# A change to a kernel

A Trainium2 kernel in raw Bass. Each change is traced through the code before it is run; then its result is given, and at the end why.

## The inputs

The reference program's inputs, by name, type and shape:

~~~text
x: float32 [8, 128, 256]
ctx_512: float32 [8, 128, 64]
L0_attn_in_proj_w: float32 [1024, 256]
L0_attn_conv_w: float32 [512, 4]
L0_attn_x_proj_w: float32 [160, 512]
L0_attn_dt_proj_w: float32 [512, 128]
L0_attn_dt_proj_b: float32 [512]
L0_attn_A_log: float32 [512, 16]
L0_attn_D: float32 [512]
L0_attn_out_proj_w: float32 [256, 512]
L0_xattn_Wq: float32 [2048, 256]
L0_xattn_w_kc_q: float32 [16, 128, 192]
L0_xattn_w_kc_kv: float32 [16, 128, 64]
L0_xattn_W_qr: float32 [16, 192, 64]
L0_xattn_W_kr: float32 [16, 64, 64]
L0_xattn_Wo: float32 [256, 2048]
L0_ffn_w_up: float32 [512, 256]
L0_ffn_w_down: float32 [256, 512]
~~~

## The kernel

This version passes the check below. Parts that the changes do not touch are left out, as marked.

~~~python
from contextlib import ExitStack
import numpy as np
import concourse.bass as bass
from concourse import mybir
F32 = mybir.dt.float32
BF16 = mybir.dt.bfloat16
ALU = mybir.AluOpType
ACT = mybir.ActivationFunctionType
AX = mybir.AxisListType
P = 128
T = 8
DM = 256
DI = 512
NST = 16
CONV = 4
RANK = 128
NH = 16
DQ = 192
HQ = DQ // 2
DC = 64
FF = 512
TOK = T * P
KM = DM // P
CI = DI // P
SG = 8
SN = NST // SG
NA = 4
RING = 4
G = 4
HG = NH // G
QC = HG * HQ // P
LN_EPS = 1e-5
Q_EPS = 1e-5
QB = 127.0
ROUND = 1.5 * 2.0 ** 23
# ... lines 36 to 38 left out
def need(eng, sem, count):
    if isinstance(count, int) and count <= 0:
        return
    eng.wait_ge(sem, count)
def decoder_layer(nc, x_fm, x_rows, wx, wz, conv_w, w_xp, w_dt, b_dt, a_log, d_skip, w_out,
                  w_q, w_kcq, w_qr, w_kr, w_kckv, w_o, ctx_kv, w_up, w_dn,
                  ident_c, rope_q, rope_kv, had, out, zs_dram, ud_dram, x1_dram):
    with ExitStack() as stack:
        def sb(name, shape, dt=F32):
            return stack.enter_context(nc.sbuf_tensor(name, shape, dt))
        def sem(name):
            return stack.enter_context(nc.semaphore(name))
        ps = stack.enter_context(nc.psum_tensor("ps", [P, 8, 512], F32))
        Mw = sb("Mw", [P, KM, 2, NH * HQ])
        Nw = sb("Nw", [P, G, 2, 4, P])
        Pw = sb("Pw", [P, NH // 2, DM])
        ident = sb("ident", [P, P])
        identb = sb("identb", [P, P], BF16)
        ones = sb("ones", [P, P])
        wupq = sb("wupq", [P, KM, FF], BF16)
        wdnq = sb("wdnq", [P, FF // P, DM], BF16)
        kv_eo = sb("kv_eo", [P, T, 2, P])
        kv_rows = sb("kv_rows", [P, T, DC])
        x1T = sb("x1T", [P, KM, TOK])
        w_out_s = sb("w_out_s", [P, CI, DM])
        reg_a = sb("reg_a", [P, 9216])
        reg_b = sb("reg_b", [P, 12288])
        reg_c = sb("reg_c", [P, 8192])
        diag = sb("diag", [P, RING, SN, P])
        yT = sb("yT", [P, CI, P])
        x_t = sb("x_t", [P, DM])
        zs_t = sb("zs_t", [P, DI])
        ud_t = sb("ud_t", [P, DI])
        x1 = sb("x1", [P, DM])
        bc = sb("bc", [P, T, 2 * NST])
        convw_s = sb("convw_s", [P, CI, CONV])
        bdt_s = sb("bdt_s", [P, CI])
        dsk_s = sb("dsk_s", [P, CI])
        rkv_s = sb("rkv_s", [P, 2, DC])
        small = sb("small", [P, 64])
        fsum, wsc, rws = small[:, 0:2], small[:, 2:4], small[:, 4:6]
# ... lines 80 to 83 left out
        sums = small[:, 28:36].rearrange("p (b h) -> p b h", b=2)
        rsum = small[:, 36:40]
        qmax, qinv, qsc, deq = small[:, 40:41], small[:, 41:42], small[:, 42:43], small[:, 43:44]
        qmax2, qinv2, qsc2, deq2 = small[:, 44:45], small[:, 45:46], small[:, 46:47], small[:, 47:48]
        stats2, aggr2 = small[:, 48:54], small[:, 54:56]
        veps2, rstd2 = small[:, 56:57], small[:, 57:58]
        shift = small[:, 58:62]
        wq_s = reg_a[:, 0:4096].rearrange("p (h m) -> p h m", h=NH)
        kcq_s = reg_a[:, 4096:7168].rearrange("p (h q) -> p h q", h=NH)
        wqr_s = reg_a[0:DC, 0:3072]
        wkr_s = reg_a[0:DC, 3072:4096]
        wo_s = reg_a[:, 4096:8192].rearrange("p (h m) -> p h m", h=NH)
        kckv_s = reg_a[:, 8192:9216]
        U = reg_b[:, 0:4096].rearrange("p (c n) -> p c n", c=CI)
        E = reg_b[:, 4096:8192].rearrange("p (c n) -> p c n", c=CI)
        RX = reg_b[:, 8192:12288].rearrange("p (c n) -> p c n", c=CI)
        xT = reg_c[:, 0:2048].rearrange("p (k n) -> p k n", k=KM)
        wx_s = reg_c[:, 2048:3072].rearrange("p (k n) -> p k n", k=KM)
        wz_s = reg_c[:, 3072:4096].rearrange("p (k n) -> p k n", k=KM)
        dtr = reg_c[:, 4096:5120]
        wxp_s = reg_c[:, 5120:5760].rearrange("p (c n) -> p c n", c=CI)
        zs_st = reg_c[:, 6144:8192].rearrange("p (b n) -> p b n", b=2)
        wdt_s = zs_t[:, :]
        diag_d = ud_t[:, :].rearrange("p (c n) -> p c n", c=CI)
        squares = [x1T[:, 0, :], x1T[:, 1, :]] + [
            Pw[:, 4 * i:4 * i + 4, :].rearrange("p a m -> p (a m)") for i in range(2)]
        ud_st = Nw[:, :, :, :, :].rearrange("p g a c n -> p (g a c n)").rearrange(
            "p (c t n) -> p c t n", c=CI, t=T)
        kv_flat = kv_eo[:, :, :, :].rearrange("p t e n -> p (t e n)")
        wup_raw, wdn_raw = kv_flat[:, 0:1024], kv_flat[:, 1024:2048]
        kvdup = diag[:, :, :, :].rearrange("p a n m -> p (a n) m")
        ctx_s = yT[:, :, :].rearrange("p c n -> p (c n)").rearrange("p (t d) -> p t d", t=T)
        Abc = reg_a[:, 0:NST * DI].rearrange("p (n d) -> p n d", n=NST)
        H = reg_b[:, 0:NST * DI].rearrange("p (n d) -> p n d", n=NST)
        dA = reg_b[:, 8192:12288].rearrange("p (b n d) -> p b n d", b=RING, n=SN)
        delta_r = reg_c[:, 0:4096].rearrange("p (t d) -> p t d", t=T)
        du_r = reg_c[:, 4096:8192].rearrange("p (t d) -> p t d", t=T)
        ropeq_s = reg_a[:, 0:1536].rearrange("p (w a c n) -> p w a c n", w=2, a=2, c=QC)
        had_s = reg_a[:, 1536:1536 + P]
        off = [0]
        def carve(n):
            off[0] += n
            return reg_b[:, off[0] - n:off[0]]
# ... lines 127 to 132 left out
        ctxn = carve(512).rearrange("p (b h n) -> p b h n", b=2, h=HG)
        ctxT = carve(1024).rearrange("p (i n) -> p i n", i=NH // 2)
        x1r = carve(256)
        xpre2 = carve(256)
        x2 = carve(256)
        x2T = carve(256).rearrange("p (k n) -> p k n", k=KM)
        qf = carve(512)
        hr = carve(512)
        hT = carve(512).rearrange("p (k n) -> p k n", k=FF // P)
        x3 = carve(256)
        xh = carve(256)
        qb16 = carve(256).bitcast(BF16)
        qT16 = carve(256).bitcast(BF16).rearrange("p (k n) -> p k n", k=FF // P)
        names = ("xT wx wz small1 xp a1 a2 a3 ffw ctx consts wout abc0 abc1 abc2 abc3").split()
        ld = {n: sem("ld_" + n) for n in names}
        pe_job = sem("pe_job")
        act_free = sem("act_free")
        dve_free = sem("dve_free")
        tap3 = sem("tap3"); conv_s = sem("conv_s"); silu_s = sem("silu_s");
        abs_s = sem("abs_s"); exp_s = sem("exp_s")
        soft_s = sem("soft_s"); sqr_s = sem("sqr_s"); delta_s = sem("delta_s"); du_s = sem("du_s"); diagd_s = sem("diagd_s")
        z_out = [sem(f"z_out{i}") for i in range(2)]; ud_out = sem("ud_out")
        kvp = sem("kvp"); kv_ready = sem("kv_ready"); kv_done = sem("kv_done")
        nzero = sem("nzero"); kvzero = sem("kvzero"); cst = sem("cst")
        ffs = sem("ffs"); ffq = sem("ffq"); nw_s = sem("nw_s"); pw_s = sem("pw_s"); mw_s = sem("mw_s")
        abc_s = sem("abc_s"); bc_s = sem("bc_s"); tok_s = sem("tok_s")
        dve_passed = sem("dve_passed"); pool_passed = sem("pool_passed"); act_passed = sem("act_passed")
        arg_s = sem("arg_s"); da_s = sem("da_s"); dah_s = sem("dah_s"); h_s = sem("h_s")
        diag_s = sem("diag_s"); y_s = sem("y_s"); st_x = sem("st_x"); st_z = sem("st_z"); st_u = sem("st_u")
        y1_s = sem("y1_s"); y2_s = sem("y2_s"); yTm = sem("yTm"); yTe = sem("yTe")
        op_s = sem("op_s"); ln1 = sem("ln1"); rs1 = sem("rs1"); x1_s = sem("x1_s")
        x1Tm = sem("x1Tm"); x1Te = sem("x1Te"); x1_out = sem("x1_out")
        ld_rope = sem("ld_rope"); ld_had = sem("ld_had")
# ... lines 166 to 170 left out
        t7m = sem("t7m"); t7e = sem("t7e"); t8m = sem("t8m"); relu_s = sem("relu_s"); sq_s = sem("sq_s")
        t9m = sem("t9m"); t9e = sem("t9e"); t10m = sem("t10m"); q2c = sem("q2c"); q2_s = sem("q2_s")
        t11m = sem("t11m"); t11e = sem("t11e"); t12m = sem("t12m"); ln3 = sem("ln3"); rs3 = sem("rs3")
        x3_s = sem("x3_s"); out_s = sem("out_s"); deq_s = sem("deq_s"); lev_s = sem("lev_s"); lev2_s = sem("lev2_s"); xh_s = sem("xh_s")
        def row(kind, *cs):
            return [(kind, c) for c in cs]
        def turns(*cs):
            return [(kind, c) for c in cs for kind in ("TDELTA", "TDU")]
        jobs = row("X", *range(CI)) + row("Z", *range(T // 2)) + row("FF", 0) + row("DTR", 0)
        jobs += row("DT", *range(CI)) + row("M", *range(NH // 2)) + row("BC", 0) + row("UD", *range(CI))
        jobs += row("KV", 0) + turns(0, 1) + row("N", *range(QC)) + turns(2, 3) + row("P", 0, 1)
        by_act = ("Z", "DTR", "KV", "P", "TDELTA", "TDU", "UD")
        pos = {job: j for j, job in enumerate(jobs)}
        freed = {}
        tally = {"act": 0, "dve": 0}
        for kind, c in jobs:
            who = "act" if kind in by_act else "dve"
            tally[who] += 1
            freed[(kind, c)] = (who, tally[who])
        def pair(job):
            return ps[:, 2 * (pos[job] % 4):2 * (pos[job] % 4) + 2, :]
        def flat(job):
            return pair(job).rearrange("p a n -> p (a n)")
        block = stack.enter_context(nc.Block())
        @block.sync
        def _(sp):
            sp.dma_start(xT, x_fm).then_inc(ld["xT"], 16)
            sp.dma_start(wx_s, wx).then_inc(ld["wx"], 16)
            sp.dma_start(convw_s[:, :, :], conv_w).then_inc(ld["small1"], 16)
            sp.dma_start(bdt_s[:, :], b_dt).then_inc(ld["small1"], 16)
            sp.dma_start(dsk_s[:, :], d_skip).then_inc(ld["small1"], 16)
            sp.dma_start(wz_s, wz).then_inc(ld["wz"], 16)
            sp.dma_start(ident[:, :], ident_c).then_inc(ld["consts"], 16)
            sp.dma_start(wxp_s, w_xp).then_inc(ld["xp"], 16)
            sp.dma_start(wdt_s, w_dt).then_inc(ld["xp"], 16)
            sp.dma_start(ctx_s, ctx_kv).then_inc(ld["ctx"], 16)
            sp.dma_start(rkv_s[:, :, :], rope_kv).then_inc(ld["ctx"], 16)
            sp.dma_start(wup_raw, w_up).then_inc(ld["ffw"], 16)
            sp.dma_start(wdn_raw, w_dn).then_inc(ld["ffw"], 16)
            sp.dma_start(wq_s, w_q).then_inc(ld["a1"], 16)
            sp.dma_start(kcq_s, w_kcq).then_inc(ld["a1"], 16)
            sp.dma_start(w_out_s[:, :, :], w_out).then_inc(ld["wout"], 16)
            for p in range(T // 2):
                sp.wait_ge(act_free, freed[("Z", p)][1])
                sp.dma_start(zs_dram[2 * p:2 * p + 2].rearrange("t b d -> b t d"),
                             zs_st[:, p % 2, :].rearrange("p (t d) -> p t d", t=2)).then_inc(z_out[p % 2], 16)
            sp.wait_ge(pe_job, pos[("M", NH // 2 - 1)] + 1)
            sp.dma_start(wqr_s, w_qr).then_inc(ld["a2"], 16)
            sp.dma_start(wkr_s, w_kr).then_inc(ld["a2"], 16)
            sp.dma_start(wo_s, w_o).then_inc(ld["a3"], 16)
            sp.dma_start(kckv_s, w_kckv).then_inc(ld["a3"], 16)
            for c in range(CI):
                sp.wait_ge(act_free, freed[("UD", c)][1])
                sp.dma_start(ud_dram[:, :, c * P:(c + 1) * P].rearrange("t b d -> b t d"),
                             ud_st[:, c]).then_inc(ud_out, 16)
            for g in range(NST // NA):
                sp.wait_ge(pe_job, pos[("N", QC - 1) if g < 2 else ("P", 1)] + 1)
                sp.dma_start(Abc[:, g * NA:(g + 1) * NA, :],
                             a_log[g * NA:(g + 1) * NA].rearrange("n d -> (n d)").partition_broadcast(P)
                             ).then_inc(ld[f"abc{g}"], 16)
            for o in z_out:
                sp.wait_ge(o, 16 * (T // 4))
            sp.wait_ge(ud_out, 16 * CI)
            def stage(t):
                need(sp, y_s, SG * t)
                sp.dma_start(ud_t[:, :], ud_dram[t]).then_inc(st_u, 16)
                need(sp, yTm, t)
                sp.dma_start(zs_t[:, :], zs_dram[t]).then_inc(st_z, 16)
                need(sp, op_s, t)
                sp.dma_start(x_t[:, :], x_rows[t]).then_inc(st_x, 16)
            def store_x1(t):
                sp.wait_ge(x1_s, t + 1)
                sp.dma_start(x1_dram[t], x1[:, :]).then_inc(x1_out, 16)
            stage(0)
            with sp.Fori(1, T) as t:
                stage(t)
                store_x1(t - 1)
            sp.wait_ge(arg_s, SG * (T - 1))
            sp.dma_start(reg_a[:, 0:1536], rope_q).then_inc(ld_rope, 16)
            sp.dma_start(had_s, had).then_inc(ld_had, 16)
            store_x1(T - 1)
            sp.wait_ge(x1_out, 16 * T)
            def stage_x1(t):
                need(sp, ln2, 4 * t - 3)
                if isinstance(t, int) and t == 0:
                    sp.wait_ge(xa_s, 1)
                sp.dma_start(x1r, x1_dram[t]).then_inc(st_x1, 16)
            def store(t):
                sp.wait_ge(x3_s, t + 1)
                sp.dma_start(out[t], x3).then_inc(out_s, 16)
# ... lines 261 to 267 left out
        def _(pe):
            def mm(o, l, r, start=True, stop=True):
                return pe.matmul(o, l, r, start=start, stop=stop)
            waited = set()
            def once(s, n):
                if (s.name, n) not in waited:
                    waited.add((s.name, n))
                    pe.wait_ge(s, n)
            for j, job in enumerate(jobs):
                kind, c = job
                if j >= 4:
                    who, n = freed[jobs[j - 4]]
                    pe.wait_ge(act_free if who == "act" else dve_free, n)
                o = pair(job)
                of = flat(job)
                if kind == "X":
                    once(ld["xT"], 16)
                    once(ld["wx"], 16)
                    for half in range(2):
                        for k in range(KM):
                            last = mm(o[:, half, :], wx_s[:, k, c * P:(c + 1) * P],
                                      xT[:, k, half * 512:(half + 1) * 512], k == 0, k == KM - 1)
                elif kind == "Z":
                    once(ld["wz"], 16)
                    for i in range(2):
                        t = 2 * c + i
                        for k in range(KM):
                            last = mm(o[:, i, :], xT[:, k, t * P:(t + 1) * P], wz_s[:, k, :],
                                      k == 0, k == KM - 1)
                elif kind == "BC":
                    for t in range(T):
                        for k in range(CI):
                            last = mm(of[:, t * 32:(t + 1) * 32], U[:, k, t * P:(t + 1) * P],
                                      wxp_s[:, k, RANK:RANK + 2 * NST], k == 0, k == CI - 1)
                elif kind == "DTR":
                    pe.wait_ge(silu_s, CI)
                    once(ld["xp"], 32)
                    for half in range(2):
                        for k in range(CI):
                            last = mm(o[:, half, :], wxp_s[:, k, 0:RANK],
                                      U[:, k, half * 512:(half + 1) * 512], k == 0, k == CI - 1)
                elif kind == "DT":
                    once(act_free, freed[("DTR", 0)][1])
                    for half in range(2):
                        last = mm(o[:, half, :], wdt_s[:, c * P:(c + 1) * P],
                                  dtr[:, half * 512:(half + 1) * 512])
                elif kind == "M":
                    once(ld["a1"], 32)
                    for i in range(2):
                        h = 2 * c + i
                        for k in range(KM):
                            last = mm(o[:, i, k * DQ:(k + 1) * DQ], wq_s[:, h, k * P:(k + 1) * P],
                                      kcq_s[:, h, :])
                elif kind == "FF":
                    pe.wait_ge(ffs, 2)
                    pe.wait_ge(cst, 2)
                    last = mm(of[:, 0:2], ones[:, :], fsum)
                elif kind == "UD":
                    once(diagd_s, CI)
                    for t in range(T):
                        last = mm(of[:, t * P:(t + 1) * P], U[:, c, t * P:(t + 1) * P], diag_d[:, c, :])
                elif kind in ("TDELTA", "TDU"):
                    once(ld["consts"], 16)
                    s, src = {"TDELTA": (delta_s, RX), "TDU": (du_s, E)}[kind]
                    pe.wait_ge(s, c + 1)
                    for t in range(T):
                        last = pe.transpose(of[:, t * P:(t + 1) * P], src[:, c, t * P:(t + 1) * P],
                                            ident[:, :])
                elif kind == "N":
                    once(ld["a2"], 32)
                    for g in range(G):
                        for ab in range(2):
                            i = 2 * g + ab
                            col = ab * NH * HQ + (QC * g + c) * P
                            last = mm(of[:, i * P:(i + 1) * P], wqr_s[:, col:col + P],
                                      wkr_s[:, (HG * g + c) * DC:(HG * g + c + 2) * DC])
                elif kind == "P":
                    once(ld["a3"], 32)
                    for i in range(4):
                        for e in range(2):
                            h = 2 * (4 * c + i) + e
                            last = mm(of[e * DC:(e + 1) * DC, i * DM:(i + 1) * DM],
                                      kckv_s[:, h * DC:(h + 1) * DC], wo_s[:, h, :])
                elif kind == "KV":
                    pe.wait_ge(kv_ready, 2)
                    for t in range(T):
                        last = pe.transpose(of[:, t * P:(t + 1) * P], kvdup[:, t, :], ident[:, :])
                last.then_inc(pe_job, 1)
            for job in jobs[-4:]:
                who, n = freed[job]
                pe.wait_ge(act_free if who == "act" else dve_free, n)
            pe.wait_ge(ld["wout"], 16)
            Y = ps[:, 4, :]
            def state_sum(t, g):
                if g == 0:
                    need(pe, y2_s, t)
                pe.wait_ge(diag_s, SG * t + g + 1)
                pe.wait_ge(h_s, SG * t + g + 1)
                for n in range(SN):
                    last = mm(Y, diag[:, g % RING, n, :], H[:, g * SN + n, :],
                              g == 0 and n == 0, False)
                if g == SG - 1:
                    pe.wait_ge(st_u, 16 * (t + 1))
                    last = mm(Y, ident[:, :], ud_t[:, :], False, True)
                last.then_inc(y_s, 1)
            def turn_y(t):
                pe.wait_ge(y2_s, t + 1)
                for c in range(CI):
                    last = pe.transpose(ps[:, 5, c * P:(c + 1) * P], zs_t[:, c * P:(c + 1) * P], ident[:, :])
                last.then_inc(yTm, 1)
            def out_proj(t):
                pe.wait_ge(st_x, 16 * (t + 1))
                need(pe, x1_s, t)
                mm(ps[:, 6, 0:DM], ident[:, :], x_t[:, :], True, False)
                pe.wait_ge(yTe, t + 1)
                for c in range(CI):
                    last = mm(ps[:, 6, 0:DM], yT[:, c, :], w_out_s[:, c, :], False, c == CI - 1)
                last.then_inc(op_s, 1)
            def turn_x1(t):
                pe.wait_ge(x1_s, t + 1)
                for k in range(KM):
                    last = pe.transpose(ps[:, 7, k * P:(k + 1) * P], x1[:, k * P:(k + 1) * P], ident[:, :])
                last.then_inc(x1Tm, 1)
            for g in range(SG):
                state_sum(0, g)
            with pe.Fori(1, T) as t:
                turn_y(t - 1)
                for g in range(SG):
                    state_sum(t, g)
                    if g == 2:
                        out_proj(t - 1)
                    elif g == 5:
                        turn_x1(t - 1)
            def project(t, g):
                k = G * t + g
                if g == 0:
                    pe.wait_ge(x1Te, t + 1)
                need(pe, ropem, k)
                for ab in range(2):
                    for c in range(QC):
                        col = (QC * g + c) * P
                        for kk in range(KM):
                            last = mm(ps[:, ab, c * P:(c + 1) * P], Mw[:, kk, ab, col:col + P],
                                      x1T[:, kk, bass.ts(t, P)], kk == 0, kk == KM - 1)
                last.then_inc(xa_s, 1)
            def to_latent(k, g):
                pe.wait_ge(radd, k + 1)
                need(pe, qev, k)
                for i in range(2):
                    parts = [(ab, i + c, 2 * i + c) for ab in range(2) for c in range(2)]
                    for n, (ab, c, tile) in enumerate(parts):
                        last = mm(ps[:, 2, i * P:(i + 1) * P], Nw[:, g, ab, tile, :], rq[:, g % 2, ab, c, :],
                                  n == 0, n == 3)
                last.then_inc(qmm, 1)
            def scores(k, t, g):
                pe.wait_ge(qev, k + 1)
                need(pe, pexp, k)
                for i in range(2):
                    last = mm(ps[:, 3, i * 256:(i + 1) * 256], qk[:, g % 2, i, :],
                              kv_eo[:, bass.ds(t, 1), :, :].rearrange("p t e n -> p (t e n)"))
                last.then_inc(smm, 1)
            def turn_prob(k, g):
                pe.wait_ge(pexp, k + 1)
                need(pe, pte, k)
                for h in range(HG):
                    last = pe.transpose(ps[:, 4, h * P:(h + 1) * P], prob[:, g % 2, h, :], ident[:, :])
                last.then_inc(ptm, 1)
            def context(k, t, g):
                pe.wait_ge(pte, k + 1)
                need(pe, nrm, k)
                for h in range(HG):
                    last = mm(ps[:, 5, h * DC:(h + 1) * DC], probT[:, g % 2, h, :],
                              kv_rows[:, bass.ds(t, 1), :].rearrange("p t d -> p (t d)"))
                last.then_inc(cxm, 1)
            def turn_ctx(k, g):
                pe.wait_ge(nrm, k + 1)
                need(pe, cte, k)
                for i in range(2):
                    last = pe.transpose(ps[:, 7, i * P:(i + 1) * P],
                                        ctxn[:, g % 2, 2 * i:2 * i + 2, :].rearrange("p h d -> p (h d)"),
                                        ident[:, :])
                last.then_inc(ctm, 1)
            tail = ps[:, 6, :]
            tail16 = tail.bitcast(BF16)
            def merge_heads(t):
                pe.wait_ge(cte, G * t + G)
                need(pe, ln3, 4 * t - 3)
                for i in range(NH // 2):
                    last = mm(tail[:, 0:DM], ctxT[:, i, :], Pw[:, i, :], i == 0, i == NH // 2 - 1)
                last.then_inc(om, 1)
# ... lines 458 to 500 left out
            def slots(t, proj, merge, ff, lag=True, scan_end=False):
                for g in range(G):
                    k = G * t + g
                    places = [{1: 7, 2: 8}, {0: 9, 3: 10}, {2: 11, 3: 12}, {2: 5, 4: 6}][g]
                    def ffn_at(place):
                        if place in places and (merge if g == 3 else ff):
                            ffn(t - 1 if g == 3 else t - 2, places[place])
# ... lines 508 to 529 left out
                    if merge and g == 2:
                        merge_heads(t - 1)
            pe.wait_ge(cst, 3)
            slots(0, True, False, False, lag=False, scan_end=True)
            pe.wait_ge(ld_had, 16)
# ... lines 535 to 540 left out
        def _(act):
            def take(job):
                act.wait_ge(pe_job, pos[job] + 1)
            act.wait_ge(ld["small1"], 48)
            for c in range(CI):
                take(("X", c))
                act.activation(U[:, c, :], flat(("X", c)), ACT.Copy,
                               scale=convw_s[:, c, CONV - 1:CONV]).then_inc(tap3, 1)
            for c in range(CI):
                act.wait_ge(dve_free, freed[("X", c)][1])
                act.activation(U[:, c, :], U[:, c, :], ACT.Silu).then_inc(silu_s, 1)
            for p in range(T // 2):
                take(("Z", p))
                if p >= 2:
                    act.wait_ge(z_out[p % 2], 16)
                act.activation(zs_st[:, p % 2, :], flat(("Z", p)), ACT.Silu).then_inc(act_free, 1)
            take(("DTR", 0))
            act.activation(dtr, flat(("DTR", 0)), ACT.Copy).then_inc(act_free, 1)
            for c in range(CI):
                take(("DT", c))
                act.activation(E[:, c, :], flat(("DT", c)), ACT.Abs, bias=bdt_s[:, c:c + 1]).then_inc(abs_s, 1)
            def squares_of(c):
                act.wait_ge(abs_s, c + 1)
                act.activation(E[:, c, :], E[:, c, :], ACT.Exp, scale=-1.0).then_inc(exp_s, 1)
                act.wait_ge(exp_s, c + 1)
                for i in range(len(LOG1P)):
                    if c >= 1:
                        act.wait_ge(soft_s, 5 * (c - 1) + (5 if i == 0 else i + 1))
                    act.activation(squares[i], E[:, c, :], ACT.Square, bias=shift[:, i:i + 1]).then_inc(sqr_s, 1)
            def turned(kind, c):
                dst = {"TDELTA": delta_r, "TDU": du_r}.get(kind)
                dst = ud_st[:, c] if kind == "UD" else dst[:, :, c * P:(c + 1) * P]
                take((kind, c))
                act.activation(dst, flat((kind, c)).rearrange("p (t n) -> p t n", t=T),
                               ACT.Copy).then_inc(act_free, 1)
            act.wait_ge(cst, 1)
            squares_of(0)
            squares_of(1)
            for c in range(CI):
                turned("UD", c)
            squares_of(2)
            squares_of(3)
            take(("KV", 0))
            act.wait_ge(kvzero, 1)
            src = flat(("KV", 0)).rearrange("p (t n) -> p t n", t=T)
            act.activation(kv_eo[0:DC, :, 0, :], src[0:DC], ACT.Copy)
            act.activation(kv_eo[DC:P, :, 1, :], src[DC:P], ACT.Copy).then_inc(act_free, 1)
            for o in z_out:
                act.wait_ge(o, 16 * (T // 4))
            for c in range(CI - 1):
                turned("TDELTA", c)
                turned("TDU", c)
            turned("TDELTA", CI - 1)
            turned("TDU", CI - 1)
            for q in range(2):
                take(("P", q))
                act.activation(Pw[:, 4 * q:4 * q + 4, :].rearrange("p a m -> p (a m)"),
                               flat(("P", q)), ACT.Copy).then_inc(act_free, 1)
            def decay(t, g):
                act.wait_ge(arg_s, SG * (t - 1) + g + 1)
                v = dA[:, g % RING]
                act.activation(v, v, ACT.Exp, scale=-1.0).then_inc(da_s, 1)
            def diags(t, g):
                need(act, y_s, SG * t + g + 1 - RING)
                act.sem_inc(act_passed, 1)
                for n in range(SN):
                    s = NST + g * SN + n
                    last = act.activation(diag[:, g % RING, n, :], ident[:, :], ACT.Copy,
                                          scale=bc[:, bass.ds(t, 1), s:s + 1].rearrange("p t n -> p (t n)"))
                last.then_inc(diag_s, 1)
            def take_y(t):
                act.wait_ge(yTm, t + 1)
                need(act, op_s, t)
                act.activation(yT[:, :, :].rearrange("p c n -> p (c n)"), ps[:, 5, :], ACT.Copy).then_inc(yTe, 1)
            def take_x1(t):
                act.wait_ge(x1Tm, t + 1)
                act.activation(x1T[:, :, bass.ts(t, P)],
                               ps[:, 7, 0:DM].rearrange("p (k n) -> p k n", k=KM), ACT.Copy).then_inc(x1Te, 1)
            act.wait_ge(act_free, freed[("KV", 0)][1])
            for g in range(RING):
                diags(0, g)
            for i in range(NST // NA):
                act.wait_ge(ld[f"abc{i}"], 16)
                v = Abc[:, i * NA:(i + 1) * NA, :]
# ... lines 625 to 635 left out
            def take_q(k, g):
                act.wait_ge(qmm, k + 1)
                need(act, smm, k - 1)
                act.activation(qk[:, g % 2].rearrange("p i n -> p (i n)"), ps[:, 2, 0:256], ACT.Copy).then_inc(qev, 1)
            def soft(k, g):
                act.wait_ge(mx, k + 1)
                need(act, ptm, k - 1)
                need(act, rcp, k - 1)
                for h in range(HG):
                    last = act.activation(prob[:, g % 2, h, :], ps[:, 3, h * P:(h + 1) * P], ACT.Exp,
                                          bias=negm[:, g % 2, h:h + 1], accum_out=sums[:, g % 2, h:h + 1])
                last.then_inc(pexp, 1)
            def take_prob(k, g):
                act.wait_ge(ptm, k + 1)
                need(act, cxm, k - 1)
                act.activation(probT[:, g % 2].rearrange("p h n -> p (h n)"), ps[:, 4, :], ACT.Copy).then_inc(pte, 1)
            def take_ctx(k, t, g):
                act.wait_ge(ctm, k + 1)
                if g == 0:
                    need(act, om, t)
                act.activation(ctxT[:, 2 * g:2 * g + 2, :].rearrange("p i n -> p (i n)"), ps[:, 7, 0:256],
                               ACT.Copy).then_inc(cte, 1)
            tail = ps[:, 6, :]
            tail16 = tail.bitcast(BF16)
            def ffn(t, step):
                if step == 5:
                    act.wait_ge(t5m, t + 1)
                    act.activation(x2T.rearrange("p k n -> p (k n)"), tail[:, 0:256], ACT.Copy).then_inc(t5e, 1)
                elif step == 9:
                    act.wait_ge(t9m, t + 1)
                    act.activation(hT.rearrange("p k n -> p (k n)"), tail, ACT.Copy).then_inc(t9e, 1)
                elif step == 7:
                    act.wait_ge(t7m, t + 1)
                    act.activation(qT16[:, 0:KM, :].rearrange("p k n -> p (k n)"), tail16[:, 0:256],
                                   ACT.Copy).then_inc(t7e, 1)
                elif step == 8:
                    act.wait_ge(t8m, t + 1)
                    act.wait_ge(deq_s, 2 * t + 1)
                    act.activation(hr, tail, ACT.Relu, scale=deq).then_inc(relu_s, 1)
                    act.wait_ge(relu_s, t + 1)
                    act.activation(hr, hr, ACT.Square).then_inc(sq_s, 1)
                elif step == 11:
                    act.wait_ge(t11m, t + 1)
                    act.activation(qT16.rearrange("p k n -> p (k n)"), tail16[:, 0:512], ACT.Copy).then_inc(t11e, 1)
# ... lines 680 to 707 left out
        def _(pool):
            for i, (a, _) in enumerate(LOG1P):
                pool.memset(shift[:, i:i + 1], -a)
            pool.memset(neghalf, -0.5).then_inc(cst, 1)
            pool.memset(ones[:, :], 1.0).then_inc(cst, 1)
            pool.wait_ge(ld["consts"], 16)
            pool.tensor_copy(identb[:, :], ident[:, :]).then_inc(cst, 1)
            pool.wait_ge(ld["small1"], 48)
            for c in range(CI):
                pool.tensor_scalar(diag_d[:, c, :], ident[:, :], dsk_s[:, c:c + 1], None, ALU.mult).then_inc(diagd_s, 1)
            pool.wait_ge(ld["ctx"], 32)
            hd = DC // 2
            cos = rkv_s[:, 0:1, :].to_broadcast([P, T, DC])
            pool.tensor_tensor(kv_rows[:, :, :], ctx_s, cos, ALU.mult).then_inc(kvp, 1)
            v = kvdup[:, :, 0:DC]
            pool.tensor_tensor(v[:, :, 0:hd], ctx_s[:, :, hd:DC],
                               rkv_s[:, 1:2, 0:hd].to_broadcast([P, T, hd]), ALU.mult).then_inc(kvp, 1)
            pool.tensor_tensor(v[:, :, hd:DC], ctx_s[:, :, 0:hd],
                               rkv_s[:, 1:2, hd:DC].to_broadcast([P, T, hd]), ALU.mult).then_inc(kvp, 1)
            pool.wait_ge(kvp, 3)
            pool.tensor_tensor(kv_rows[:, :, :], kv_rows[:, :, :], v, ALU.add).then_inc(kvp, 1)
            pool.wait_ge(kvp, 4)
            for e in range(2):
                pool.tensor_copy(kvdup[:, :, e * DC:(e + 1) * DC], kv_rows[:, :, :]).then_inc(kv_ready, 1)
            pool.wait_ge(ffq, 2)
            pool.memset(kv_eo[:, :, :, :], 0.0).then_inc(kvzero, 1)
            def delta_u(c):
                pool.wait_ge(delta_s, c + 1)
                pool.tensor_tensor(E[:, c, :], RX[:, c, :], U[:, c, :], ALU.mult).then_inc(du_s, 1)
            delta_u(0)
            delta_u(1)
            pool.wait_ge(ud_out, 16 * CI)
            pool.memset(Nw[:, :, :, :, :], 0.0).then_inc(nzero, 1)
            delta_u(2)
            def arg(t, g):
                pool.wait_ge(abc_s, g * SN // NA + 1)
                pool.wait_ge(h_s, SG * t + g + 1 - RING)
                pool.sem_inc(pool_passed, 1)
                pool.tensor_tensor(dA[:, g % RING], delta_r[:, bass.ds(t, 1), :].to_broadcast([P, SN, DI]),
                                   Abc[:, g * SN:(g + 1) * SN, :], ALU.mult).then_inc(arg_s, 1)
            def rstd_of(v, r, s, n, o):
                pool.wait_ge(s, n)
                pool.tensor_tensor(r, v, neghalf, ALU.pow).then_inc(o, 1)
            pool.wait_ge(act_free, freed[("TDELTA", CI - 1)][1])
            with pool.Fori(1, T) as t:
                for g in range(SG):
# ... lines 754 to 756 left out
            def rope_sum(k, g):
                pool.wait_ge(ropem, k + 1)
                need(pool, qmm, k - 1)
                pool.tensor_tensor(rq[:, g % 2].rearrange("p a c n -> p (a c n)"),
                                   pc[:, g % 2].rearrange("p a c n -> p (a c n)"),
                                   psn[:, g % 2].rearrange("p a c n -> p (a c n)"), ALU.add).then_inc(radd, 1)
            def slots(t, proj, merge, ff):
                for g in range(G):
                    if proj:
                        rope_sum(G * t + g, g)
                    if ff and g == 2:
                        rstd_of(veps2, rstd2, ln3, 4 * t - 4, rs3)
                    if merge and g == 2:
                        rstd_of(veps2, rstd2, ln2, 4 * t, rs2)
# ... lines 771 to 777 left out
        def _(dve):
            def take(job):
                dve.wait_ge(pe_job, pos[job] + 1)
            n_conv = 0
            for c in range(CI):
                dve.wait_ge(tap3, c + 1)
                take(("X", c))
                xin = flat(("X", c))
                for back in range(1, CONV):
                    lag = back * P
                    ins = dve.scalar_tensor_tensor(
                        U[:, c, lag:TOK], xin[:, 0:TOK - lag], convw_s[:, c, CONV - 1 - back:CONV - back],
                        U[:, c, lag:TOK], ALU.mult, ALU.add)
                    if back < CONV - 1:
                        n_conv += 1
                        ins.then_inc(conv_s, 1)
                        dve.wait_ge(conv_s, n_conv)
                    else:
                        ins.then_inc(dve_free, 1)
            dve.wait_ge(ld["ffw"], 32)
            dve.tensor_reduce(fsum[:, 0:1], wup_raw, AX.X, ALU.add, apply_absolute_value=True).then_inc(ffs, 1)
            dve.tensor_reduce(fsum[:, 1:2], wdn_raw, AX.X, ALU.add, apply_absolute_value=True).then_inc(ffs, 1)
            take(("FF", 0))
            dve.tensor_scalar(wsc, flat(("FF", 0))[:, 0:2], 1.0 / (FF * DM), Q_EPS, ALU.mult,
                              ALU.max).then_inc(dve_free, 1)
            dve.wait_ge(dve_free, freed[("FF", 0)][1])
            dve.reciprocal(rws, wsc).then_inc(ffs, 1)
            dve.wait_ge(ffs, 3)
# ... lines 806 to 813 left out
            def take_query_products(p):
                take(("M", p))
                for i in range(2):
                    h = 2 * p + i
                    last = dve.tensor_copy(
                        Mw[:, :, :, h * HQ:(h + 1) * HQ],
                        pair(("M", p))[:, i, 0:2 * DQ].rearrange("p (k a j) -> p k a j", k=KM, a=2))
                last.then_inc(dve_free, 1)
            def softplus(c):
                acc = squares[0]
                for i, (_, b) in enumerate(LOG1P):
                    dve.wait_ge(sqr_s, len(LOG1P) * c + i + 1)
                    if i == 0:
                        dve.tensor_scalar(acc, acc, b * b, LOG1P_LEAD, ALU.add, ALU.mult).then_inc(soft_s, 1)
                    else:
                        dve.scalar_tensor_tensor(acc, squares[i], b * b, acc, ALU.add, ALU.mult).then_inc(soft_s, 1)
                    dve.wait_ge(soft_s, 5 * c + i + 1)
                dve.tensor_tensor(E[:, c, :], E[:, c, :], acc, ALU.mult).then_inc(soft_s, 1)
                dve.wait_ge(soft_s, 5 * c + 5)
                dve.wait_ge(dve_free, freed[("DT", c)][1])
                dve.tensor_tensor(RX[:, c, :], RX[:, c, :], E[:, c, :], ALU.add).then_inc(delta_s, 1)
            for c in range(CI):
                dve.wait_ge(abs_s, c + 1)
                dve.tensor_scalar(RX[:, c, :], flat(("DT", c)), bdt_s[:, c:c + 1], 0.0, ALU.add,
                                  ALU.max).then_inc(dve_free, 1)
            for p in range(NH // 2):
                take_query_products(p)
            softplus(0)
            take(("BC", 0))
            dve.tensor_copy(bc[:, :, :].rearrange("p t n -> p (t n)"),
                            flat(("BC", 0))[:, 0:T * 2 * NST]).then_inc(dve_free, 1)
            softplus(1)
            softplus(2)
            softplus(3)
            dve.wait_ge(delta_s, CI)
            dve.wait_ge(du_s, CI - 1)
            dve.tensor_tensor(E[:, CI - 1, :], RX[:, CI - 1, :], U[:, CI - 1, :], ALU.mult).then_inc(du_s, 1)
            dve.wait_ge(nzero, 1)
            nv = Nw[:, :, :, :, :].rearrange("p g a c n -> p (g a) c n")
            lo, hi = slice(0, DC), slice(DC, P)
            pieces = {0: [((0, 96), 0, lo, lo), ((96, 128), 0, hi, hi)],
                      1: [((0, 64), 1, hi, lo), ((64, 128), 2, lo, hi)],
                      2: [((0, 32), 3, lo, lo), ((32, 64), 3, hi, hi), ((64, 128), 3, hi, hi)]}
            for c in range(QC):
                take(("N", c))
                src = flat(("N", c)).rearrange("p (x n) -> p x n", n=P)
                for (p0, p1), tile, dst, frm in pieces[c]:
                    last = dve.tensor_copy(nv[p0:p1, :, tile, dst], src[p0:p1, :, frm])
                last.then_inc(dve_free, 1)
            dve.wait_ge(act_free, freed[("TDU", CI - 1)][1])
            def state_decay(t, g):
                k = SG * (t - 1) + g
                dve.wait_ge(da_s, k + 1)
                dve.tensor_tensor(dA[:, g % RING], dA[:, g % RING], H[:, g * SN:(g + 1) * SN, :],
                                  ALU.mult).then_inc(dah_s, 1)
            def state_add(t, g):
# ... lines 870 to 875 left out
                for n in range(SN):
                    s = g * SN + n
                    b = bc[:, bass.ds(t, 1), s:s + 1].rearrange("p t n -> p (t n)")
                    if first:
                        last = dve.tensor_scalar(H[:, s, :], du, b, None, ALU.mult)
# ... lines 881 to 884 left out
            def gate(t):
                dve.wait_ge(y_s, SG * t + SG)
                dve.wait_ge(st_z, 16 * (t + 1))
                dve.tensor_tensor(zs_t[:, :], ps[:, 4, :], zs_t[:, :], ALU.mult).then_inc(y2_s, 1)
            def center(chain, start, xin, st, ag, ve):
                dve.bn_stats(st, xin).then_inc(chain, 1)
                dve.wait_ge(chain, start + 1)
                dve.sem_inc(dve_passed, 1)
                dve.bn_aggr(ag, st).then_inc(chain, 1)
                dve.wait_ge(chain, start + 2)
                dve.tensor_scalar(ve, ag[:, 1:2], LN_EPS, None, ALU.add).then_inc(chain, 1)
            def norm1_stats(t):
                dve.wait_ge(op_s, t + 1)
                center(ln1, 3 * t, ps[:, 6, 0:DM], stats, aggr, veps)
            def norm1(t):
                dve.wait_ge(rs1, t + 1)
                need(dve, x1_out, 16 * t)
                need(dve, x1Tm, t)
                dve.tensor_scalar(x1[:, :], ps[:, 6, 0:DM], aggr[:, 0:1], rstd, ALU.subtract,
                                  ALU.mult).then_inc(x1_s, 1)
            for g in range(SG):
                state_add(0, g)
            with dve.Fori(1, T) as t:
                state_decay(t, 0)
                for g in range(SG):
# ... lines 910 to 912 left out
                    if g == 0:
                        gate(t - 1)
                    elif g == 4:
                        norm1_stats(t - 1)
                    elif g == 5:
                        norm1(t - 1)
            def rope(k, g):
                dve.wait_ge(xa_s, k + 1)
                need(dve, radd, k - 1)
                v = ps[:, 0:2, 0:QC * P].rearrange("p a (c n) -> p a c n", c=QC)
                dve.tensor_tensor(pc[:, g % 2], v, ropeq_s[:, 0], ALU.mult)
                dve.tensor_tensor(psn[:, g % 2, ::-1], v, ropeq_s[:, 1], ALU.mult).then_inc(ropem, 1)
            def row_max(k, g):
                dve.wait_ge(smm, k + 1)
                need(dve, pexp, k - 1)
                dve.tensor_reduce(negm[:, g % 2], ps[:, 3, :].rearrange("p (h n) -> p h n", h=HG), AX.X,
                                  ALU.max, negate=True).then_inc(mx, 1)
            def normalize(k, g):
                dve.wait_ge(cxm, k + 1)
                dve.reciprocal(rsum, sums[:, g % 2]).then_inc(rcp, 1)
                dve.wait_ge(rcp, k + 1)
                need(dve, ctm, k - 1)
                dve.tensor_tensor(ctxn[:, g % 2], ps[:, 5, 0:256].rearrange("p (h d) -> p h d", h=HG),
                                  rsum.unsqueeze(2).to_broadcast([P, HG, DC]), ALU.mult).then_inc(nrm, 1)
            tail = ps[:, 6, :]
            def norm2(t):
# ... lines 939 to 984 left out
            def norm3(t):
                dve.wait_ge(ln3, 4 * t + 1)
                center(ln3, 4 * t + 1, xpre2, stats2, aggr2, veps2)
                dve.wait_ge(rs3, t + 1)
                need(dve, out_s, 16 * t)
                dve.tensor_scalar(x3, xpre2, aggr2[:, 0:1], rstd2, ALU.subtract, ALU.mult).then_inc(x3_s, 1)
# ... lines 991 to 1022 left out
def _rope_tables(length, dim):
    inv = (np.float32(1.0) / np.power(np.float32(10000.0), np.arange(0, dim, 2, dtype=np.float32)
                                      / np.float32(dim))).astype(np.float32)
    f = np.arange(length, dtype=np.float32)[:, None] * inv[None, :]
    return (np.repeat(np.sin(f), 2, axis=-1).astype(np.float32),
            np.repeat(np.cos(f), 2, axis=-1).astype(np.float32))
def _hadamard(n):
    h = np.ones((1, 1), np.float32)
    while h.shape[0] < n:
        h = np.block([[h, h], [h, -h]])
    return h.astype(np.float32)
def _tiles(a):
    k, n = a.shape
    return np.ascontiguousarray(a.reshape(k // P, P, n).transpose(1, 0, 2))
# ... lines 1037 to 1050 left out
def kernel(**inputs):
# ... lines 1052 to 1059 left out
        "x_fm": _tiles(x.reshape(TOK, DM).T),
        "x_rows": c(x),
        "wx": _tiles(w_in[:DI].T),
        "wz": _tiles(w_in[DI:].T),
# ... lines 1064 to 1075 left out
        "w_o": _tiles(a["L0_xattn_Wo"].T),
# ... lines 1077 to 1082 left out
    args = [nc.dram_tensor(n, v.shape, F32, kind="ExternalInput").ap() for n, v in arrays.items()]
    args.append(nc.dram_tensor("out", (T, P, DM), F32, kind="ExternalOutput").ap())
    args += [nc.dram_tensor(n, (T, P, w), F32, kind="Internal").ap()
# ... lines 1086 to 1090 left out
~~~

## The check

Each version is built for the chip and then run in the instruction-level simulator with its race detector on. The run must end, and the outputs must be finite and agree with the reference within bounds. A version can fail by a data race, a semaphore race, a deadlock, NaN or inf, wrong values, a read of memory that it has not written, or a refusal by the build. The simulator fills memory that was never written with NaN and refuses most reads of bytes that still belong to an earlier tile.

## Change 1, to the kernel above

~~~diff
--- before.py
+++ after.py
@@ -90,8 +90,8 @@
         shift = small[:, 58:62]
         wq_s = reg_a[:, 0:4096].rearrange("p (h m) -> p h m", h=NH)
         kcq_s = reg_a[:, 4096:7168].rearrange("p (h q) -> p h q", h=NH)
-        wqr_s = reg_a[0:DC, 0:3072]
-        wkr_s = reg_a[0:DC, 3072:4096]
+        wqr_s = reg_a[:, 0:3072]
+        wkr_s = reg_a[:, 3072:4096]
         wo_s = reg_a[:, 4096:8192].rearrange("p (h m) -> p h m", h=NH)
         kckv_s = reg_a[:, 8192:9216]
         U = reg_b[:, 0:4096].rearrange("p (c n) -> p c n", c=CI)
@@ -104,6 +104,7 @@
         wxp_s = reg_c[:, 5120:5760].rearrange("p (c n) -> p c n", c=CI)
         zs_st = reg_c[:, 6144:8192].rearrange("p (b n) -> p b n", b=2)
         wdt_s = zs_t[:, :]
+        bcT = x_t[:, :]
         diag_d = ud_t[:, :].rearrange("p (c n) -> p c n", c=CI)
         squares = [x1T[:, 0, :], x1T[:, 1, :]] + [
             Pw[:, 4 * i:4 * i + 4, :].rearrange("p a m -> p (a m)") for i in range(2)]
@@ -143,7 +144,7 @@
         xh = carve(256)
         qb16 = carve(256).bitcast(BF16)
         qT16 = carve(256).bitcast(BF16).rearrange("p (k n) -> p k n", k=FF // P)
-        names = ("xT wx wz small1 xp a1 a2 a3 ffw ctx consts wout abc0 abc1 abc2 abc3").split()
+        names = ("xT xT2 wx wz small1 xp a1 a2 a3 ffw ctx consts wout abc0 abc1 abc2 abc3").split()
         ld = {n: sem("ld_" + n) for n in names}
         pe_job = sem("pe_job")
         act_free = sem("act_free")
@@ -153,7 +154,7 @@
         soft_s = sem("soft_s"); sqr_s = sem("sqr_s"); delta_s = sem("delta_s"); du_s = sem("du_s"); diagd_s = sem("diagd_s")
         z_out = [sem(f"z_out{i}") for i in range(2)]; ud_out = sem("ud_out")
         kvp = sem("kvp"); kv_ready = sem("kv_ready"); kv_done = sem("kv_done")
-        nzero = sem("nzero"); kvzero = sem("kvzero"); cst = sem("cst")
+        nzero = sem("nzero"); wzero = sem("wzero"); kvzero = sem("kvzero"); cst = sem("cst")
         ffs = sem("ffs"); ffq = sem("ffq"); nw_s = sem("nw_s"); pw_s = sem("pw_s"); mw_s = sem("mw_s")
         abc_s = sem("abc_s"); bc_s = sem("bc_s"); tok_s = sem("tok_s")
         dve_passed = sem("dve_passed"); pool_passed = sem("pool_passed"); act_passed = sem("act_passed")
@@ -177,7 +178,7 @@
         def turns(*cs):
             return [(kind, c) for c in cs for kind in ("TDELTA", "TDU")]
         jobs = row("X", *range(CI)) + row("Z", *range(T // 2)) + row("FF", 0) + row("DTR", 0)
-        jobs += row("DT", *range(CI)) + row("M", *range(NH // 2)) + row("BC", 0) + row("UD", *range(CI))
+        jobs += row("DT", *range(CI)) + row("BC", 0) + row("UD", *range(CI)) + row("BCT", 0) + row("M", *range(NH // 2))
         jobs += row("KV", 0) + turns(0, 1) + row("N", *range(QC)) + turns(2, 3) + row("P", 0, 1)
         by_act = ("Z", "DTR", "KV", "P", "TDELTA", "TDU", "UD")
         pos = {job: j for j, job in enumerate(jobs)}
@@ -194,8 +195,9 @@
         block = stack.enter_context(nc.Block())
         @block.sync
         def _(sp):
-            sp.dma_start(xT, x_fm).then_inc(ld["xT"], 16)
             sp.dma_start(wx_s, wx).then_inc(ld["wx"], 16)
+            sp.dma_start(xT[:, :, 0:512], x_fm[:, :, 0:512]).then_inc(ld["xT"], 16)
+            sp.dma_start(xT[:, :, 512:TOK], x_fm[:, :, 512:TOK]).then_inc(ld["xT2"], 16)
             sp.dma_start(convw_s[:, :, :], conv_w).then_inc(ld["small1"], 16)
             sp.dma_start(bdt_s[:, :], b_dt).then_inc(ld["small1"], 16)
             sp.dma_start(dsk_s[:, :], d_skip).then_inc(ld["small1"], 16)
@@ -214,15 +216,15 @@
                 sp.wait_ge(act_free, freed[("Z", p)][1])
                 sp.dma_start(zs_dram[2 * p:2 * p + 2].rearrange("t b d -> b t d"),
                              zs_st[:, p % 2, :].rearrange("p (t d) -> p t d", t=2)).then_inc(z_out[p % 2], 16)
-            sp.wait_ge(pe_job, pos[("M", NH // 2 - 1)] + 1)
-            sp.dma_start(wqr_s, w_qr).then_inc(ld["a2"], 16)
-            sp.dma_start(wkr_s, w_kr).then_inc(ld["a2"], 16)
-            sp.dma_start(wo_s, w_o).then_inc(ld["a3"], 16)
-            sp.dma_start(kckv_s, w_kckv).then_inc(ld["a3"], 16)
             for c in range(CI):
                 sp.wait_ge(act_free, freed[("UD", c)][1])
                 sp.dma_start(ud_dram[:, :, c * P:(c + 1) * P].rearrange("t b d -> b t d"),
                              ud_st[:, c]).then_inc(ud_out, 16)
+            sp.wait_ge(pe_job, pos[("M", NH // 2 - 1)] + 1)
+            sp.dma_start(wqr_s[0:DC], w_qr).then_inc(ld["a2"], 16)
+            sp.dma_start(wkr_s[0:DC], w_kr).then_inc(ld["a2"], 16)
+            sp.dma_start(wo_s, w_o).then_inc(ld["a3"], 16)
+            sp.dma_start(kckv_s, w_kckv).then_inc(ld["a3"], 16)
             for g in range(NST // NA):
                 sp.wait_ge(pe_job, pos[("N", QC - 1) if g < 2 else ("P", 1)] + 1)
                 sp.dma_start(Abc[:, g * NA:(g + 1) * NA, :],
@@ -241,6 +243,7 @@
             def store_x1(t):
                 sp.wait_ge(x1_s, t + 1)
                 sp.dma_start(x1_dram[t], x1[:, :]).then_inc(x1_out, 16)
+            sp.wait_ge(pe_job, pos[("BCT", 0)] + 1)
             stage(0)
             with sp.Fori(1, T) as t:
                 stage(t)
@@ -284,6 +287,8 @@
                     once(ld["xT"], 16)
                     once(ld["wx"], 16)
                     for half in range(2):
+                        if half:
+                            once(ld["xT2"], 16)
                         for k in range(KM):
                             last = mm(o[:, half, :], wx_s[:, k, c * P:(c + 1) * P],
                                       xT[:, k, half * 512:(half + 1) * 512], k == 0, k == KM - 1)
@@ -295,10 +300,16 @@
                             last = mm(o[:, i, :], xT[:, k, t * P:(t + 1) * P], wz_s[:, k, :],
                                       k == 0, k == KM - 1)
                 elif kind == "BC":
-                    for t in range(T):
-                        for k in range(CI):
-                            last = mm(of[:, t * 32:(t + 1) * 32], U[:, k, t * P:(t + 1) * P],
-                                      wxp_s[:, k, RANK:RANK + 2 * NST], k == 0, k == CI - 1)
+                    for k in range(CI):
+                        for j in range(T // 2):
+                            last = mm(of[j * 2 * NST:(j + 1) * 2 * NST, 0:2 * P],
+                                      wxp_s[:, k, RANK:RANK + 2 * NST],
+                                      U[:, k, j * 2 * P:(j + 1) * 2 * P], k == 0, k == CI - 1)
+                elif kind == "BCT":
+                    pe.wait_ge(dve_free, freed[("BC", 0)][1])
+                    once(ld["consts"], 16)
+                    for i in range(2):
+                        last = pe.transpose(of[:, i * P:(i + 1) * P], bcT[:, i * P:(i + 1) * P], ident[:, :])
                 elif kind == "DTR":
                     pe.wait_ge(silu_s, CI)
                     once(ld["xp"], 32)
@@ -335,6 +346,7 @@
                                             ident[:, :])
                 elif kind == "N":
                     once(ld["a2"], 32)
+                    once(wzero, 1)
                     for g in range(G):
                         for ab in range(2):
                             i = 2 * g + ab
@@ -575,11 +587,10 @@
                                ACT.Copy).then_inc(act_free, 1)
             act.wait_ge(cst, 1)
             squares_of(0)
-            squares_of(1)
             for c in range(CI):
                 turned("UD", c)
+            squares_of(1)
             squares_of(2)
-            squares_of(3)
             take(("KV", 0))
             act.wait_ge(kvzero, 1)
             src = flat(("KV", 0)).rearrange("p (t n) -> p t n", t=T)
@@ -587,7 +598,10 @@
             act.activation(kv_eo[DC:P, :, 1, :], src[DC:P], ACT.Copy).then_inc(act_free, 1)
             for o in z_out:
                 act.wait_ge(o, 16 * (T // 4))
-            for c in range(CI - 1):
+            turned("TDELTA", 0)
+            turned("TDU", 0)
+            squares_of(3)
+            for c in range(1, CI - 1):
                 turned("TDELTA", c)
                 turned("TDU", c)
             turned("TDELTA", CI - 1)
@@ -735,9 +749,13 @@
                 pool.wait_ge(delta_s, c + 1)
                 pool.tensor_tensor(E[:, c, :], RX[:, c, :], U[:, c, :], ALU.mult).then_inc(du_s, 1)
             delta_u(0)
-            delta_u(1)
             pool.wait_ge(ud_out, 16 * CI)
             pool.memset(Nw[:, :, :, :, :], 0.0).then_inc(nzero, 1)
+            pool.wait_ge(pe_job, pos[("M", NH // 2 - 1)] + 1)
+            pool.wait_ge(nzero, 1)
+            pool.memset(reg_a[DC:P, 0:4096], 0.0).then_inc(wzero, 1)
+            pool.wait_ge(wzero, 1)
+            delta_u(1)
             delta_u(2)
             def arg(t, g):
                 pool.wait_ge(abc_s, g * SN // NA + 1)
@@ -836,12 +854,15 @@
                 dve.wait_ge(abs_s, c + 1)
                 dve.tensor_scalar(RX[:, c, :], flat(("DT", c)), bdt_s[:, c:c + 1], 0.0, ALU.add,
                                   ALU.max).then_inc(dve_free, 1)
+            take(("BC", 0))
+            dve.tensor_copy(bcT, flat(("BC", 0))[:, 0:2 * P]).then_inc(dve_free, 1)
+            softplus(0)
+            take(("BCT", 0))
+            dve.tensor_copy(bc[:, :, :].rearrange("p (j i) n -> p i j n", i=2),
+                            flat(("BCT", 0))[:, 0:2 * P].rearrange("p (i j n) -> p i j n", i=2, n=2 * NST)
+                            ).then_inc(dve_free, 1)
             for p in range(NH // 2):
                 take_query_products(p)
-            softplus(0)
-            take(("BC", 0))
-            dve.tensor_copy(bc[:, :, :].rearrange("p t n -> p (t n)"),
-                            flat(("BC", 0))[:, 0:T * 2 * NST]).then_inc(dve_free, 1)
             softplus(1)
             softplus(2)
             softplus(3)
~~~

### Trace

1. Hunks in order.
 - `wqr_s`, `wkr_s` grow from 64 to 128 partitions of reg_a columns 0:4096.
 - `bcT = x_t[:, :]`: new alias, [128, 256] fp32.
 - Semaphores `ld_xT2` and `wzero` are added.
 - `jobs`: BC and UD move before M, and a new BCT is added.
 - SP: wx first, xT in two halves, UD stores before the a2/a3 loads, partition slices on the a2 loads, a wait for BCT before `stage(0)`.
 - PE: X waits for xT2 at half 1. BC puts four 32-partition blocks in one bank. BCT does two transposes. N waits for `wzero`.
 - ACT: `squares_of` and `turned` are reordered.
 - Pool: `delta_u(1)` moves, and a memset of `reg_a[DC:P, 0:4096]` is added.
 - DVE: BC copy, `softplus(0)`, BCT copy, then the M products.

2. Job positions: X 0-3, Z 4-7, FF 8, DTR 9, DT 10-13, BC 14, UD 15-18, BCT 19, M 20-27, KV 28, TDELTA0 29, TDU0 30, TDELTA1 31, TDU1 32, N 33-35, turns(2,3) 36-39, P 40-41. `act_free` counts: Z 1-4, DTR 5, UD 6-9, KV 10, TDELTA0 11, TDU0 12, up to TDU3 18, P 19-20. `dve_free` counts: X 1-4, FF 5, DT 6-9, BC 10, BCT 11, M 12-19, N 20-22. The ACT text runs Z, DTR, UD, KV, turns, P. The DVE text runs X, FF, DT, BC, BCT, M, N. BCT is not in `by_act`, and DVE does increment `dve_free` for it. Every count names the intended event.

3. xT halves. Does anything read columns 512:1024 before they land? X job 0 half 1 runs `once(ld["xT2"], 16)`. Z reads tokens up to 1023 but follows in the PE stream. Each half has its own semaphore with one increment of 16, so no partial count can satisfy a wait.

4. BC arithmetic. For each k, `lhsT = wxp_s[:, k, 128:160]` is [128, 32], `rhs` is U[:, k, j*256:(j+1)*256], and the output is `of[j*32:(j+1)*32, 0:256]`: 32 rows by 256 fp32 in one bank. Row j*32+n, column i*128+p holds token p of t = 2j+i. For j=3 the rows are 96:128 and the tokens 768:1024.

5. Do the four interleaved groups clear one another? At k=0 each j starts with start=True while the other groups are open in the same bank. The Trainium skill's PSUM page states that groups in different 32-partition quadrants of one bank are independent, and each j owns one whole quadrant. Is a start partition of 96 legal? The TensorE page names 0/32/64/96 as tile positions, with the output's start partition choosing the column, and reports a measured 4×4 packing. It also marks quadrant 3 of an `xbus_sel` table as a hardware bug, but that concerns the weight bus selection and not this placement. No printed rule refuses row 96; a builder check on that start would be unseen. All columns use the same row group, so this is not the forbidden case of different row tiles sharing a bank.

6. BC copy and transposes. DVE reads 128 × 256 of PSUM, all of it written, into `bcT`. PE's BCT waits `dve_free >= 10`, then transposes two 128 × 128 blocks. The result at column i*128 + j*32 + n is token p of t = 2j+i. The final copy views the source as `p (i j n)` with i=2, j=4, n=32, and bc as `p (j i) n -> p i j n`, hence t = 2j+i. Each side has the shape [128, 2, 4, 32]. Middle case i=1, j=2: source columns 192:224, destination t=5; U columns for j=2, i=1 begin at 640 = 5*128. The values agree. All operands are fp32, and DVE has one PSUM input.

7. x_t reuse. Could the x_rows DMA overwrite `bcT` while PE reads it? `stage(0)` skips the `op_s` wait since t=0, but `sp.wait_ge(pe_job, pos[("BCT", 0)] + 1)`, value 20, now precedes it. That increment rides on the last transpose, and the TensorE page states matmuls complete in program order. The DVE write of `bcT` precedes through dve_free 10. Closed.

8. Readers of bc. Do ACT's `diags` see the completed copy? The copy increments `dve_free` to 11. M3 at position 23 waits for position 19, thus dve_free 11, and ACT's `take(("KV", 0))` needs pe_job 29. `diags` follows. DVE's `state_add` (partly left out) follows a wait for TDU3 on act_free, behind the same chain.

9. Deadlock hunt, early part. BC waits for DT0 (dve 6), fed by ACT's Abs and the DVE loop. UD3 at 18 waits BC (dve 10), and DVE's BC copy stands before `softplus(0)`. ACT runs `squares_of(0)` without any soft_s wait, then UD. BCT waits UD0 (act 6) and dve 10. `softplus(0)` needs sqr_s 4, all from `squares_of(0)`. The M jobs need UD1-3, BCT and then earlier M jobs. Nothing turns back on itself.

10. Deadlock hunt, later part. `squares_of(1)` waits soft_s 5, then `squares_of(2)` waits soft_s 10, which comes from `softplus(1)` after M; M needs nothing further from ACT after UD. KV at 28 waits M4. ACT then takes TDELTA0 (delta_s 1) and TDU0 (du_s 1, `delta_u(0)`). `squares_of(3)` waits soft_s 15, given by `softplus(2)`. N's release by DVE comes after `softplus(3)` and du_s 3; Pool's `delta_u(2)` supplies that without N. PE at TDU1 waits du_s 2: Pool's `delta_u(1)` waits ud_out 64, nzero, pe_job 28 and delta_s 2, all met by work before TDU1. TDELTA2 waits TDU1, which ACT takes after `squares_of(3)`. The order runs through to P.

11. SP order. UD stores precede the M wait; M jobs use a1, issued far earlier. Pool's ud_out wait depends only on UD. The a2 loads still wait pe_job 28, the last reader of `wq_s`. No loop.

12. Zero rows. Who writes partitions 64:128 of columns 0:4096 before N reads them? Pool does, after pe_job 28, so every M read of `wq_s` in those bytes is over; the DMA of wq_s precedes through PE. The a2 DMAs write partitions 0:64 only, disjoint. N waits a2 at 32 and wzero at 1, thus contracts 64 real rows plus 64 zero rows on both operands. Abc loads over reg_a follow N's pe_job 36 or later. `kcq_s` starts at 4096 and is untouched. The memset is legal SBUF work for Pool.

13. Buffer lives under the new ACT order. TDELTA writes reg_c 0:4096 (xT, wx, wz), long read. TDU0 writes over dtr and wxp_s, whose last readers, DT and BC, precede it on PE. `zs_st` is guarded by the z_out waits. squares in x1T and Pw: reuse is still gated by soft_s; P's writes to Pw come after `squares_of(3)`, whose products DVE has consumed before TDELTA3. Nw as ud_st is zeroed only after ud_out 64. `delta_u(1)` overwrites E[:,1] after delta_s 2, when E's last softplus read is done. du_s rises through c=0, 1, 2 on Pool, then 3 on DVE after du_s 3, so order still names the right c.

14. Left-out lines (`_constants`, `quantize`, `state_add`, `slots` and others) show no changed text; no fault is rested on them. Two semaphores are added, and the listed ones stay below the 256 on the core, of which some are reserved. SBUF gains no allocation.

15. Weighing: no race, cycle, unwritten read or index error emerged. The riskiest new access is the BC output at rows 96:128 in a bank shared by four open groups; quadrant independence of the accumulate bits closes its values, and a builder refusal of that start is the residual doubt. The x_t alias is closed by the pe_job wait. The forecast is that the version passes.

Verdict before the run: it passes the check (chance of passing: 77 in 100).

### Result

The version passed the check.

## Why change 1 passed

A near version failed with a data race:

~~~text
RaceCondition: Serialization hazard (Pool instruction with Q7 core 4 writing SBUF partitions 64-79 then Pool instruction with Q7 core 0 writing SBUF partitions 64-79): the earlier instruction is Pool instruction #25 and engine Pool is only synchronized with Pool instructions through #20 when the current instruction issues; two Q7 cores both reading, or both writing, the same 16 SBUF partitions at the same time can corrupt data and hang the Pool engine (seen on trn2 hardware). Make the Pool engine wait for the earlier instruction's completion before it issues the current one.
Earlier instruction:
[cut]
~~~

From that version to this one:

~~~diff
--- before.py
+++ after.py
@@ -753,5 +753,7 @@
             pool.memset(Nw[:, :, :, :, :], 0.0).then_inc(nzero, 1)
             pool.wait_ge(pe_job, pos[("M", NH // 2 - 1)] + 1)
+            pool.wait_ge(nzero, 1)
             pool.memset(reg_a[DC:P, 0:4096], 0.0).then_inc(wzero, 1)
+            pool.wait_ge(wzero, 1)
             delta_u(1)
             delta_u(2)
~~~

The most fragile place is Pool's added memset. `pool.memset(reg_a[DC:P, 0:4096], 0.0)` starts at partition 64, so its Q7 core 0 serves partitions 64-79. Its Pool neighbours, the memset of `Nw` before it and `delta_u(1)` after it, start at 0, so core 4 serves 64-79.

The rule comes from two places. The Trainium skill's GPSIMD page says consecutive Pool instructions are no barrier between Q7 cores; the message adds that two cores both reading, or both writing, the same 16 partitions can corrupt data and hang the engine.

`pool.wait_ge(nzero, 1)` makes the `Nw` memset complete first. `pool.wait_ge(wzero, 1)` holds `delta_u(1)` until the new memset is done.

The near version lacks both waits. Its message, core 4 writing and then core 0 writing 64-79, fits the first pair. It does not name the buffers, but the later instruction has core 0 on 64-79, and the new memset is the only printed Pool instruction that starts at 64; in the second pair core 0 would come first. The numbers agree: after the `kvp` add, whose completion `pool.wait_ge(kvp, 4)` awaits, up to and including the `Nw` memset, come five Pool instructions (two copies, the `kv_eo` memset, `delta_u(0)`, the `Nw` memset), matching #20 to #25. The pe_job wait orders M on PE, not the `Nw` memset.

The second pair, memset then `delta_u(1)`, was not tested alone: the near version lacks its wait too, but the message printed reports the first pair.

The trace in hindsight. The forecast was right, but the real risk was not examined. Step 12 closed the new memset as "legal SBUF work for Pool" without asking which Q7 core serves partitions 64:128 beside its neighbours. Step 10 listed `nzero` only in the deadlock hunt, and `wzero` appears only as an added semaphore and as N's wait.

The job positions, the semaphore counts and the i=1, j=2 example recount correctly.

The result settles step 5's doubt about the build refusing an output at row 96. It settles nothing on the chip about that start. Step 14 rested no fault on left-out lines, and step 8 leaned on `state_add`, partly left out.

To carry over. When a change adds a Pool instruction whose operand starts at another partition than its Pool neighbours, count the Q7 cores from each start and look for a completion wait both before and after it wherever two cores meet the same 16 partitions.
